# Two half-step top-2 expert layers around rotary linear attention

A Trainium2 kernel in raw Bass, and a series of changes to it. Each change is traced through the code, then its result is given.

The kernel takes sixteen groups of 512 tokens through three streams: an expert layer `f1`, linear attention `at`, and a second expert layer `f2` that runs SHIFT = 5 groups behind `f1`. Every engine unrolls the same `pipeline` over t, and `chunks` gives each of an iteration's 24 places the up and down chunks that belong there. The tensor engine transposes into `tp`, multiplies expert chunks in `hp`, and accumulates the expert outputs in the two `yp` banks; the scalar engine evacuates and squares, the pool engine forms low parts of split operands, and the vector engine does the masking, routing and residual additions. `xT` is one buffer that all three streams share, and `tp` is one PSUM bank used in turn. Semaphores, most of which count groups or chunks, order the hand-overs between engines.

## The inputs

The reference program's inputs, by name, type and shape:

~~~text
L0_attn_x: float32 [32, 256, 128]
L0_attn_W_qkv: float32 [128, 384]
L0_attn_W_out: float32 [128, 128]
L0_ffn_router_w: float32 [8, 128]
L0_ffn_w1: float32 [128, 1536]
L0_ffn_w2: float32 [1536, 128]
~~~

## The kernel

This version passes the check below. Parts that the changes do not touch are left out, as marked.

~~~python
from contextlib import ExitStack
import numpy as np
import concourse.bass as bass
from concourse import mybir
F32 = mybir.dt.float32
F32R = mybir.dt.float32r
ALU = mybir.AluOpType
ACT = mybir.ActivationFunctionType
AX = mybir.AxisListType
B, T, D = 32, 256, 128
P = 128
RT = T // P
BG = 2
TG = BG * RT
NTOK = TG * P
NG = B // BG
NT = B * RT
HEADS, HD = 16, 8
HALF = HD // 2
WIDTHS = [128] * 4 + [256] * 4
EXP = len(WIDTHS)
WTOT = sum(WIDTHS)
NC = WTOT // P
CQ = NC // TG
STAGE = NC // 2
PLACES = 2 * NC
DOWN_BEHIND = 9
EXPERT = [e for e, w_ in enumerate(WIDTHS) for _ in range(w_ // P)]
TOPK = 2
PAD = 96
PIECES = [(0, 2), (2, 4), (4, 6), (6, 8)]
PIECE_FROM = [sum(WIDTHS[:e0]) // P for e0, _ in PIECES]
PIECE_TO = [sum(WIDTHS[:e1]) // P for _, e1 in PIECES]
TINY = 1.2e-38
ROOT_CUT = 2e-19
KVW = D + HEADS
ROPE_BASE = 500000.0
EPS = 1e-5
SHIFT = 5
T_FIRST, T_LAST = -3, NG + SHIFT
class Step:
    def __init__(self, i, a, c, trips):
        self.i, self.a, self.c, self.trips = i, a, c, trips
    def __add__(self, k):
        return Step(self.i, self.a, self.c + k, self.trips)
    def __sub__(self, k):
        return self + (-k)
    def __mul__(self, k):
        return Step(self.i, self.a * k, self.c * k, self.trips)
    @property
    def last(self):
        return self.c + self.a * (self.trips - 1)
    @property
    def value(self):
        return self.i * self.a + self.c
def first(v):
    return v.c if isinstance(v, Step) else v
def last(v):
    return v.last if isinstance(v, Step) else v
def value(v):
    return v.value if isinstance(v, Step) else v
def due(v):
    assert (first(v) > 0) == (last(v) > 0)
    return first(v) > 0
def live(n):
    return first(n) >= 0 and last(n) < NG
def first_time(stream, n):
    return stream and not isinstance(n, Step) and n == 0
def done(n):
    if last(n) <= 0:
        return 0
    if first(n) >= NG:
        return NG
    assert first(n) >= 0 and last(n) <= NG
    return n
def pipeline(eng, iteration):
    for t in range(T_FIRST, T_LAST + 1):
        iteration(t, t % 2)
def constant_columns():
# ... lines 80 to 90 left out
    parts = {
        "ident": np.eye(P),
        "expert": np.broadcast_to(np.arange(EXP)[None, :], (P, EXP)),
        "cos_q": cos_k[tok].T * scale,
        "sin_q": (sin_k[tok].T * scale)[swapped],
        "cos_k": cos_k.reshape(P, RT * D),
        "sin_k": sin_k.reshape(P, RT * D),
        "same_head": head_qk[:, None] == head_v[None, :],
        "in_head": head_qk[:, None] == np.arange(HEADS)[None, :],
    }
    where, at = {}, 0
    for name, v in parts.items():
        where[name] = (at, at + v.shape[1])
        at += v.shape[1]
    return np.concatenate([np.asarray(v, np.float32) for v in parts.values()], 1), where
CONST, WHERE = constant_columns()
def build(nc, x_in, wqkv, wout, router, w1, w2, const, out, rows):
    ctx = ExitStack()
    with ctx:
        def sb(name, shape, dt=F32):
            return ctx.enter_context(nc.sbuf_tensor(name, shape, dt))
        def sem(name):
            return ctx.enter_context(nc.semaphore(name))
        FFN = ("f1", "f2")
        STREAMS = ("f1", "at", "f2")
# ... lines 116 to 134 left out
        xn = {s: sb(f"xn_{s}", [P, TG, D]) for s in STREAMS}
        xT = sb("xT", [P, NTOK])
        xT = {s: xT for s in STREAMS}
        nx = {"f1": 2, "at": 1, "f2": 2}
        x_hi = {s: [sb(f"x_hi_{s}{u}", [P, NTOK], F32R) for u in range(nx[s])] for s in STREAMS}
        x_lo = {s: [sb(f"x_lo_{s}{u}", [P, NTOK], F32R) for u in range(nx[s])] for s in STREAMS}
        bn = {s: sb(f"bn_{s}", [P, TG, 6]) for s in STREAMS}
# ... lines 142 to 160 left out
        cw_sum = {s: sb(f"cw_sum_{s}", [P, 1]) for s in FFN}
        yT = sb("yT", [P, NTOK])
        qb, eq = sb("qb", [P, BG, T]), sb("eq", [P, BG, T])
        qf = sb("qf", [P, NTOK])
# ... lines 165 to 173 left out
        def cc(name):
            a, b = WHERE[name]
            return con[:, a:b]
# ... lines 177 to 184 left out
        bank = [ctx.enter_context(nc.psum_tensor(f"bank{i}", [P, 512], F32)) for i in range(8)]
        tp = bank[0]
        hp = bank[1:3]
        yp = {"f1": bank[3], "f2": bank[4]}
        a0, a1, a2 = bank[5:8]
        q_sum = a0[:].rearrange("p (b t) -> p b t", b=BG)
# ... lines 191 to 199 left out
        def per(name, keys):
            return {s: sem(f"s_{name}_{s}") for s in keys}
# ... lines 202 to 207 left out
        s_t = per("t", STREAMS)
        s_xT = per("xT", STREAMS)
        s_hi = per("hi", STREAMS)
        s_lo = per("lo", STREAMS)
        s_logit = per("logit", FFN)
# ... lines 213 to 234 left out
        s_p2 = per("p2", FFN)
        s_yT = per("yT", FFN)
        s_y = per("y", FFN)
        s_x = per("x", FFN)
        names = "q qa qb xq eq qf kv ka kb v xk ek kf state kvm kvs nd den rden attn at atT y x2".split()
        A = {n: sem(f"s_a_{n}") for n in names}
        other = {"f1": "f2", "f2": "f1"}
        off = {"f1": 0, "f2": SHIFT}
        def turns(s, t):
            return done(t + 1 + (1 if s == "f2" else 0) - off[other[s]])
        def alone(s, t):
            return not live(t + 1 - SHIFT) if s == "f1" else not live(t + 2)
        def lonely(s, n):
            return n < SHIFT if s == "f1" else n >= NG - 1 - SHIFT
        def aside(s, n):
            return lonely(s, n) and ((SHIFT - n) % 2 == 1 if s == "f1" else (NG - SHIFT - n) % 2 == 0)
        def y_bank(s, n):
            return yp[other[s] if aside(s, n) else s]
        def chunks(t, place, behind=0):
            out = []
            for s, start in (("f1", 0), ("f2", NC)):
                for back in range(2):
                    k = place + PLACES * back - start - behind
                    step = 2 if alone(s, t - back) else 1
                    n = t - back + 1 - off[s]
                    if live(n) and k % step == 0 and 0 <= k // step < NC:
                        out.append((s, n, k // step, back))
            return out
        x_dram = x_in.rearrange("b (p r) d -> p b (r d)", r=RT)
# ... lines 264 to 267 left out
        def _(sp):
            def load(n, u):
                g, before = value(n), value((n - u) * 8)
                if due((n - u) * 8):
                    sp.wait_ge(s_load[u], before)
                    sp.sem_inc(s_gate_sp, 1)
                sp.dma_start(x_rows[:, bass.ds(g * BG, BG), :], x_dram[:, bass.ds(g * BG, BG), :]) \
                    .then_inc(s_load[u], 16)
            def load_pairs(n, trips):
                with sp.Fori(0, trips) as i:
                    for u in range(2):
                        load(Step(i, 2, n + u, trips), u)
            def broadcast(s, n):
# ... lines 281 to 292 left out
                sp.sem_inc(s_gate_sp, 1)
                if s == "f2" and not due(n):
                    sp.wait_ge(s_w1lo, 1)
                    sp.wait_ge(s_w2lo, 1)
# ... lines 297 to 304 left out
            def store(n):
                if not live(n):
                    return
                g, final = value(n), value(n + 1)
                sp.wait_ge(s_x["f2"], final)
                sp.sem_inc(s_gate_sp, 1)
                sp.dma_start(o_dram[:, bass.ds(g * BG, BG), :], x_rows[:, bass.ds(g * BG, BG), :]) \
                    .then_inc(s_store, 16)
            def iteration(t, par):
                broadcast("f2", t + 1 - SHIFT)
                broadcast("f1", t + 2)
                if first_time(True, t + 2):
                    load_pairs(4, 3)
                if first_time(True, t + 1):
                    load_pairs(10, NG // 2 - 5)
                if alone("f2", t - 2):
                    store(t - 1 - SHIFT)
                if not alone("f2", t - 1):
                    store(t - SHIFT)
            first_part = WHERE["expert"][1]
# ... lines 325 to 334 left out
            pipeline(sp, iteration)
            sp.wait_ge(s_store, NG * 16)
        @block.tensor
        def _(pe):
            mm = nc.tensor.matmul
            def tp_free(t, pos):
                n = [done(m + (pos > k)) for k, m in
                     enumerate((t + 2, t + 1 - SHIFT, t - 1, t + 2 - SHIFT, t + 2))]
                if due(n[0]):
                    pe.wait_ge(s_ex["f1"], value(n[0]))
                if due(n[1]):
                    pe.wait_ge(s_gr["f2"], value(n[1]))
                if due(n[2]):
                    pe.wait_ge(s_xT["at"], value(n[2]))
                if due(n[3]):
                    pe.wait_ge(s_ex["f2"], value(n[3]))
                if due(n[4]):
                    pe.wait_ge(s_gr["f1"], value(n[4]))
            def transpose(s, n, t, pos):
                if not live(n):
                    return
                pe.wait_ge(s_xn[s], value(n + 1))
                tp_free(t, pos)
                for k in range(TG):
                    i = nc.tensor.transpose(tp[:, k * P:(k + 1) * P], xn[s][:, k, :], ident)
                i.then_inc(s_t[s], 1)
            def weight_rows(s, n, t, pos):
                if not live(n):
                    return
                pe.wait_ge(s_gt[s], value(n + 1))
                tp_free(t, pos)
                nc.tensor.transpose(tp[0:EXP * TG, 0:P], g_tok[s][:].rearrange("p e k -> p (e k)"), ident) \
                    .then_inc(s_ct[s], 1)
            def logits(s, n):
                if not live(n):
                    return
                pe.wait_ge(s_xT[s], value(n + 1))
                if first_time(s == "f1", n):
                    pe.wait_ge(s_router, 16)
                for k in range(TG):
                    i = mm(tp[:, k * P:k * P + PAD], xT[s][:, k * P:(k + 1) * P], router_sb[:], start=True, stop=True)
                i.then_inc(s_logit[s], 1)
            def up(s, n, c, t, par):
                u = (par + 1 + off[s]) % 2
                if c == 0:
                    pe.wait_ge(s_lo[s], value(n + 1))
                    if first_time(s == "f1", n):
                        pe.wait_ge(s_w1lo, 1)
                if c < 2:
                    m = turns(s, t) * NC
                    if due(m):
                        pe.wait_ge(s_z[other[s]], value(m))
                m = n * NC + max(c - 1, 0)
                if due(m):
                    pe.wait_ge(s_z[s], value(m))
                w = slice(c * P, (c + 1) * P)
                o = hp[c % 2][:]
                mm(o, w1_hi[:, w], x_hi[s][u][:], start=True, stop=False)
                mm(o, w1_hi[:, w], x_lo[s][u][:], start=False, stop=False)
                mm(o, w1_lo[:, w], x_hi[s][u][:], start=False, stop=True).then_inc(s_p1[s], 1)
            def down(s, n, c):
                pe.wait_ge(s_hlo[s], value(n * NC + c + 1))
                if c == 0:
                    two_banks = n <= SHIFT if s == "f1" else n > NG - SHIFT
                    if two_banks and n >= 2:
                        pe.wait_ge(s_x[s], n - 1)
                    elif s == "f2" and aside(s, n):
                        pe.wait_ge(s_x["f1"], NG)
                    elif not two_banks and n >= 1:
                        pe.wait_ge(s_x[s], n)
                    if s == "f2" and n == 0:
                        pe.wait_ge(s_x["f1"], SHIFT)
                    if first_time(s == "f1", n):
                        pe.wait_ge(s_w2lo, 1)
                o = y_bank(s, n)[:]
                mm(o, w2_hi[:, c, :], h_hi[:, c, :], start=(c == 0), stop=False)
                mm(o, w2_hi[:, c, :], h_lo[:, c, :], start=False, stop=False)
                i = mm(o, w2_lo[:, c, :], h_hi[:, c, :], start=False, stop=(c == NC - 1))
                if c % CQ == CQ - 1:
                    i.then_inc(s_p2[s], 1)
            def back(s, n):
                if not live(n):
                    return
                pe.wait_ge(s_yT[s], value(n + 1))
                o = y_bank(s, n)
                for k in range(TG):
                    i = nc.tensor.transpose(o[:, k * D:(k + 1) * D], yT[:, k * P:(k + 1) * P], ident)
                i.then_inc(s_y[s], 1)
            def quarter(t, j, par):
                for place in range(CQ * j, CQ * (j + 1)):
                    for s, n, c, ago in chunks(t, place):
                        up(s, n, c, t - ago, (par + ago) % 2)
                    for s, n, c, ago in chunks(t, place, DOWN_BEHIND):
                        down(s, n, c)
            def split_product(o, parts):
                for k, (a, b) in enumerate(parts):
                    i = mm(o, a, b, start=(k == 0), stop=(k == len(parts) - 1))
                return i
            def q(n):
                if not live(n):
                    return
                pe.wait_ge(s_lo["at"], value(n + 1))
                if first_time(True, n):
                    pe.wait_ge(s_wa_lo, 1)
                if due(n):
                    pe.wait_ge(A["attn"], value(n))
                hi, lo = x_hi["at"][0][:], x_lo["at"][0][:]
                split_product(a0[:], [(wq_hi[:], hi), (wq_hi[:], lo), (wq_lo[:], hi)]).then_inc(A["q"], 1)
            def kv(n, b):
                if not live(n):
                    return
                if b == 0:
                    if due(n):
                        pe.wait_ge(A["x2"], value(n))
                else:
                    if due(n):
                        pe.wait_ge(A["atT"], value(n))
                for r in range(RT):
                    c = slice((b * RT + r) * P, (b * RT + r + 1) * P)
                    hi, lo = x_hi["at"][0][:, c], x_lo["at"][0][:, c]
                    i = split_product((a2, a1)[b][:, r * 2 * D:(r + 1) * 2 * D],
                                      [(hi, wkv_hi[:]), (lo, wkv_hi[:]), (hi, wkv_lo[:])])
                i.then_inc(A["kv"], 1)
# ... lines 458 to 471 left out
            def attend(n):
                if not live(n):
                    return
                pe.wait_ge(A["kvs"], value(n + 1))
                for b in range(BG):
                    for r in range(RT):
                        k = b * RT + r
                        i = mm((a2, a0)[b][:, r * 2 * D:r * 2 * D + KVW], qf[:, k * P:(k + 1) * P],
                               kvm[:, b, :], start=True, stop=True)
                i.then_inc(A["nd"], 1)
            def attn_transpose(n):
                if not live(n):
                    return
                pe.wait_ge(A["attn"], value(n + 1))
                for k in range(TG):
                    i = nc.tensor.transpose(a1[:, k * P:(k + 1) * P], attn[:, k, :], ident)
                i.then_inc(A["at"], 1)
            def out_proj(n):
                if not live(n):
                    return
                pe.wait_ge(A["atT"], value(n + 1))
                if first_time(True, n):
                    pe.wait_ge(s_wout, 16)
                for k in range(TG):
                    i = mm(a2[:, k * D:(k + 1) * D], attnT[:, k * P:(k + 1) * P], wout_sb[:], start=True, stop=True)
                i.then_inc(A["y"], 1)
            pe.wait_ge(s_ident, 16)
            def iteration(t, par):
# ... lines 500 to 502 left out
                logits("f1", t + 2)
                quarter(t, 1, par)
                weight_rows("f2", t + 1 - SHIFT, t, 1)
                attend(t - 2)
                quarter(t, 2, par)
                transpose("at", t - 1, t, 2)
                quarter(t, 3, par)
                attn_transpose(t - 2)
                if alone("f1", t - 1):
                    back("f1", t)
                if not alone("f2", t - 1):
                    back("f2", t - SHIFT)
                transpose("f2", t + 2 - SHIFT, t, 3)
                quarter(t, 4, par)
                out_proj(t - 2)
                q(t - 1)
                logits("f2", t + 2 - SHIFT)
                quarter(t, 5, par)
                weight_rows("f1", t + 2, t, 4)
                quarter(t, 6, par)
                kv(t - 1, 0)
                kv(t - 1, 1)
                quarter(t, 7, par)
                if alone("f2", t - 1):
                    back("f2", t - SHIFT)
                if not alone("f1", t):
                    back("f1", t + 1)
            pipeline(pe, iteration)
        @block.scalar
        def _(act):
            fn = nc.scalar.activation
            first_part = WHERE["expert"][1]
            act.dma_start(con[:, 0:first_part], const[:, 0:first_part]).then_inc(s_ident, 16)
            act.wait_ge(s_zero, 1)
            act.dma_start(router_sb[:, 0:EXP], router).then_inc(s_router, 16)
            def norm(s, n):
                if not live(n):
                    return
                act.wait_ge(s_nb[s], value(n + 1))
                if due(n):
                    act.wait_ge(s_t[s], value(n))
                for k in range(TG):
                    tile = x_sb[:, bass.ds(value(n * TG + k), 1), :].rearrange("p a d -> p (a d)")
                    i = fn(xn[s][:, k, :], tile, ACT.Identity, bias=nbias[s][:, k:k + 1], scale=rstd[s][:, k:k + 1])
                i.then_inc(s_xn[s], 1)
            def evacuate_x(s, n, t, pos):
                if not live(n):
                    return
                act.wait_ge(s_t[s], value(n + 1))
                for q, m in (("f1", t + 2), ("at", t - 1), ("f2", t + 2 - SHIFT)):
                    m = done(m + 1 if STREAMS.index(q) < pos else m)
                    if due(m):
                        act.wait_ge(s_lo[q], value(m))
                fn(xT[s][:], tp[:], ACT.Copy).then_inc(s_xT[s], 1)
            def exp_logits(s, n):
                if not live(n):
                    return
                act.wait_ge(s_logit[s], value(n + 1))
                if due(n):
                    act.wait_ge(s_odds[s], value(n))
                l = tp[:].rearrange("p (k e) -> p k e", k=TG)[:, :, 0:EXP]
                fn(ex[s][:], l, ACT.Exp, scale=-1.0).then_inc(s_ex[s], 1)
                if due(n):
                    act.wait_ge(s_prob[s], value(n))
                act.wait_ge(s_ex[s], value(n + 1))
                fn(odds[s][:], ex[s][:], ACT.Identity, bias=c_one[:, 0:1]).then_inc(s_odds[s], 1)
            def rows_of_weights(s, n):
                if not live(n):
                    return
                act.wait_ge(s_ct[s], value(n + 1))
                if due(n):
                    act.wait_ge(s_gd[s], value(n * 16))
                fn(g_row[s][:], tp[0:EXP * TG, 0:P], ACT.Relu, bias=c_cut[0:EXP * TG, 0:1]).then_inc(s_gr[s], 1)
            def squares(t, j):
                todo = [k for place in range(CQ * j, CQ * (j + 1)) for k in chunks(t, place)]
                for k in range(len(todo) + 1):
                    if k < len(todo):
                        s, n, c, ago = todo[k]
                        h = hid[:, c % STAGE, :]
                        act.wait_ge(s_z[s], value(n * NC + c + 1))
                        fn(h, h, ACT.Square).then_inc(s_sq[s], 1)
                    if k > 0:
                        s, n, c, ago = todo[k - 1]
                        if c % CQ == 0 or k == 1:
                            m = turns(s, t - ago) * TG + (c // CQ + 1 - TG)
                            if due(m):
                                act.wait_ge(s_p2[other[s]], value(m))
                            m = n * TG + (c // CQ + 1 - TG)
                            if due(m):
                                act.wait_ge(s_p2[s], value(m))
                        act.wait_ge(s_sq[s], value(n * NC + c + 1))
                        fn(h_hi[:, c, :], hid[:, c % STAGE, :], ACT.Copy).then_inc(s_hhi[s], 1)
            def copy_yT(s, n, t):
                if not live(n):
                    return
                act.wait_ge(s_p2[s], value(n * TG + TG))
                if due(n):
                    act.wait_ge(s_y[s], value(n))
                m = done(t - SHIFT + 1) if s == "f1" else done(t + 1)
                if due(m):
                    act.wait_ge(s_y[other[s]], value(m))
                fn(yT[:], y_bank(s, n)[:], ACT.Copy, scale=0.5).then_inc(s_yT[s], 1)
            def exp_q(n):
                if live(n):
                    act.wait_ge(A["xq"], value(n + 1))
                    fn(eq[:], q_sum, ACT.Exp, bias=minus_one[:, 0:1]).then_inc(A["eq"], 1)
            def exp_k(n):
                if live(n):
                    act.wait_ge(A["xk"], value(n + 1))
                    fn(ek[:], ka[:], ACT.Exp, bias=minus_one[:, 0:1]).then_inc(A["ek"], 1)
            def copy_v(n):
                if not live(n):
                    return
                for b in range(BG):
                    act.wait_ge(A["kb"], value(n * BG + b + 1))
                    if b == 0:
                        if due(n):
                            act.wait_ge(A["state"], value(n))
                    src = (a2, a1)[b][:].rearrange("p (r c) -> p r c", r=RT)[:, :, D:2 * D]
                    fn(v_sb[:, b * RT:(b + 1) * RT, 0:D], src, ACT.Copy).then_inc(A["v"], 1)
            def copy_attnT(n):
                if live(n):
                    act.wait_ge(A["at"], value(n + 1))
                    fn(attnT, a1[:], ACT.Copy).then_inc(A["atT"], 1)
            act.wait_ge(s_pconst, 1)
            def iteration(t, par):
                n1, n2, n2_last = t + 1, t + 1 - SHIFT, t - SHIFT
                evacuate_x("f1", t + 2, t, 0)
                squares(t - 1, 7)
                norm("at", t - 1)
                exp_logits("f1", t + 2)
                squares(t, 0)
# ... lines 635 to 637 left out
                if not live(t - SHIFT):
                    norm("f1", t + 3)
                if alone("f1", t - 1):
                    copy_yT("f1", t, t - 1)
                evacuate_x("at", t - 1, t, 1)
                if not alone("f2", t - 1):
                    copy_yT("f2", n2_last, t)
                squares(t, 2)
# ... lines 646 to 654 left out
                if first_time(True, t + 3):
                    act.wait_ge(s_w1, 16)
                    fn(w1_hi[:], w1_raw, ACT.Copy).then_inc(s_w1hi, 1)
                if first_time(True, t + 2):
                    act.wait_ge(s_w2, 16)
                    fn(w2_hi[:], w2_raw.rearrange("p (c d) -> p c d", c=NC), ACT.Copy).then_inc(s_w2hi, 1)
                if not alone("f1", t):
                    copy_yT("f1", n1, t)
                if alone("f2", t - 1):
                    copy_yT("f2", n2_last, t)
                squares(t, 6)
# ... lines 666 to 671 left out
        def _(pool):
# ... lines 673 to 679 left out
            gp.memset(c_mone[:], -1.0).then_inc(s_pconst, 1)
            pool.wait_ge(s_pconst, 1)
            def inv_std(s, n):
                if not live(n):
                    return
                pool.wait_ge(s_mv[s], value(n + 1))
                gp.tensor_tensor(ve[s][:], mv[s][:, :, 1], c_eps[:], ALU.add).then_inc(s_ve[s], 1)
                gp.tensor_tensor(nm[s][:], mv[s][:, :, 0], c_mone[:], ALU.mult).then_inc(s_ve[s], 1)
                pool.wait_ge(s_ve[s], value(n * 2 + 2))
                gp.tensor_tensor(rstd[s][:], ve[s][:], c_mhalf[:], ALU.pow).then_inc(s_rstd[s], 1)
                pool.wait_ge(s_rstd[s], value(n + 1))
                gp.tensor_tensor(nbias[s][:], nm[s][:], rstd[s][:], ALU.mult).then_inc(s_nb[s], 1)
            def low_part(s, n, par):
                if not live(n):
                    return
                u = par if nx[s] == 2 else 0
                pool.wait_ge(s_hi[s], value(n + 1))
                gp.tensor_tensor(x_lo[s][u][:], xT[s][:], x_hi[s][u][:].bitcast(F32), ALU.subtract).then_inc(s_lo[s], 1)
            def root_of_weights(s, n):
                if not live(n):
                    return
                pool.wait_ge(s_cwt[s], value(n + 1))
                gp.tensor_tensor(root[s][:], cwt[s][:], c_half[:], ALU.pow).then_inc(s_root[s], 1)
            def remainders(t, *places):
                for place in places:
                    for s, n, c, _ in chunks(t, place):
                        pool.wait_ge(s_hhi[s], value(n * NC + c + 1))
                        gp.tensor_tensor(h_lo[:, c, :], hid[:, c % STAGE, :], h_hi[:, c, :].bitcast(F32),
                                         ALU.subtract).then_inc(s_hlo[s], 1)
            def iteration(t, par):
# ... lines 710 to 716 left out
                remainders(t, 7)
                low_part("at", t - 1, 0)
                remainders(t, 8, 9, 10)
                low_part("f2", t + 2 - SHIFT, (par + SHIFT) % 2)
                remainders(t, 11)
                remainders(t, 12, 13, 14, 15)
                inv_std("at", t)
                remainders(t, 16, 17, 18)
                root_of_weights("f2", t + 2 - SHIFT)
# ... lines 726 to 728 left out
                if first_time(True, t + 2):
                    pool.wait_ge(s_w2hi, 1)
                    gp.tensor_tensor(w2_lo[:], w2_raw.rearrange("p (c d) -> p c d", c=NC),
                                     w2_hi[:].bitcast(F32), ALU.subtract).then_inc(s_w2lo, 1)
            pipeline(pool, iteration)
        @block.vector
        def _(dve):
# ... lines 736 to 740 left out
            def split_w1():
                dve.wait_ge(s_w1hi, 1)
                v.tensor_tensor(w1_lo[:], w1_raw, w1_hi[:].bitcast(F32), ALU.subtract).then_inc(s_w1lo, 1)
            def split_attention_weights():
                dve.wait_ge(s_wqkv, 16)
                wq, wkv = wqkv_raw[:, 0:D], wqkv_raw[:, D:3 * D]
                v.tensor_copy(wq_hi[:], wq)
                v.tensor_copy(wkv_hi[:], wkv).then_inc(s_wa_hi, 1)
                dve.wait_ge(s_wa_hi, 1)
                v.tensor_tensor(wq_lo[:], wq, wq_hi[:].bitcast(F32), ALU.subtract)
                v.tensor_tensor(wkv_lo[:], wkv, wkv_hi[:].bitcast(F32), ALU.subtract).then_inc(s_wa_lo, 1)
            def stats(s, n, par):
                if not live(n):
                    return
                if s == "f1":
                    dve.wait_ge(s_load[par], value(n * 8 + (16 - 8 * par)))
                elif s == "at":
                    dve.wait_ge(s_x["f1"], value(n + 1))
                else:
                    dve.wait_ge(A["x2"], value(n + 1))
                if due(n):
                    dve.wait_ge(s_nb[s], value(n))
                dve.sem_inc(s_gate, 1)
                for k in range(TG):
                    tile = x_sb[:, bass.ds(value(n * TG + k), 1), :].rearrange("p a d -> p (a d)")
                    i = v.bn_stats(bn[s][:, k, :], tile)
                i.then_inc(s_bn[s], 1)
            def mean_variance(s, n):
                if not live(n):
                    return
                dve.wait_ge(s_bn[s], value(n + 1))
                dve.sem_inc(s_gate, 1)
                for k in range(TG):
                    i = v.bn_aggr(mv[s][:, k, :], bn[s][:, k, :])
                i.then_inc(s_mv[s], 1)
            def high_part(s, n, par):
                if not live(n):
                    return
                u = par if nx[s] == 2 else 0
                dve.wait_ge(s_xT[s], value(n + 1))
                v.tensor_copy(x_hi[s][u][:], xT[s][:]).then_inc(s_hi[s], 1)
            def take_sigmoid(s, n):
                if live(n):
                    dve.wait_ge(s_odds[s], value(n + 1))
                    v.reciprocal(prob[s][:], odds[s][:]).then_inc(s_prob[s], 1)
            def best_two(s, n):
                if not live(n):
                    return
                dve.wait_ge(s_prob[s], value(n + 1))
                dve.sem_inc(s_gate, 1)
                for k in range(TG):
                    i = v.max(best[s][:, k, 1:], prob[s][:, k, :])
                i.then_inc(s_best[s], 1)
            def where_two(s, n):
                if not live(n):
                    return
                dve.wait_ge(s_best[s], value(n + 1))
                dve.sem_inc(s_gate, 1)
                v.tensor_reduce(tot[s][:], best[s][:, :, 0:1 + TOPK], AX.X, ALU.add).then_inc(s_tot[s], 1)
                for k in range(TG):
                    i = v.max_index(which[s][:, k, :], best[s][:, k, 1:], prob[s][:, k, :])
                i.then_inc(s_which[s], 1)
                dve.wait_ge(s_tot[s], value(n + 1))
                v.reciprocal(rtot[s][:], tot[s][:]).then_inc(s_rtot[s], 1)
            def weigh_two(s, n, step):
                if not live(n):
                    return
                if step == 0:
                    dve.wait_ge(s_rtot[s], value(n + 1))
                    v.tensor_tensor(cw[s][:], best[s][:, :, 1:1 + TOPK], rtot[s][:].unsqueeze(2).to_broadcast([P, TG, TOPK]),
                                    ALU.mult).then_inc(s_cw[s], 1)
                elif step == 1:
                    dve.wait_ge(s_cw[s], value(n + 1))
                    v.tensor_scalar(cwt[s][:], cw[s][:], TINY, 0.0, ALU.max, ALU.add, accum_out=cw_sum[s][:]) \
                        .then_inc(s_cwt[s], 1)
            def choose_two(s, n):
                if not live(n):
                    return
                dve.wait_ge(s_which[s], value(n + 1))
                v.tensor_tensor(chosen[s][:], which[s][:, :, 0:TOPK].unsqueeze(3).to_broadcast([P, TG, TOPK, EXP]),
                                expert, ALU.is_equal).then_inc(s_chosen[s], 1)
            def spread_roots(s, n, step):
                if not live(n):
                    return
                if step == 0:
                    dve.wait_ge(s_root[s], value(n + 1))
                    dve.wait_ge(s_chosen[s], value(n + 1))
                    v.tensor_tensor(pick[s][:], chosen[s][:], root[s][:].unsqueeze(3).to_broadcast([P, TG, TOPK, EXP]),
                                    ALU.mult).then_inc(s_pick[s], 1)
                elif step == 1:
                    dve.wait_ge(s_pick[s], value(n + 1))
                    if due(n):
                        dve.wait_ge(s_ct[s], value(n))
                    v.tensor_reduce(g_tok[s][:].rearrange("p e k -> p k e"), pick[s][:].rearrange("p k i e -> p k e i"),
                                    AX.X, ALU.add).then_inc(s_gt[s], 1)
            def weighted(t, place):
                for s, n, c, ago in chunks(t, place):
                    if c in PIECE_FROM:
                        dve.wait_ge(s_ga[s][PIECE_FROM.index(c)], value(n * 16 + 16))
                    m = n * NC + (c - STAGE + 1)
                    if due(m):
                        dve.wait_ge(s_hlo[s], value(m))
                    m = turns(s, t - ago) * NC + (c - STAGE + 1)
                    if c < STAGE and due(m):
                        dve.wait_ge(s_hlo[other[s]], value(m))
                    dve.wait_ge(s_p1[s], value(n * NC + c + 1))
                    v.scalar_tensor_tensor(hid[:, c % STAGE, :], hp[c % 2][:], 0.0, g_all[s][:, EXPERT[c], :],
                                           ALU.max, ALU.mult).then_inc(s_z[s], 1)
            def add_moe(s, n):
                if live(n):
                    y = y_bank(s, n)
                    dve.wait_ge(s_y[s], value(n + 1))
                    tiles = x_sb[:, bass.ds(value(n * TG), TG), :]
                    v.tensor_tensor(tiles, y[:].rearrange("p (k d) -> p k d", k=TG), tiles, ALU.add) \
                        .then_inc(s_x[s], 1)
            def rope_q_sin(n):
                if live(n):
                    if first_time(True, n):
                        dve.wait_ge(s_con, 16)
                    dve.wait_ge(A["q"], value(n + 1))
                    for here, there in ((0, P // 2), (P // 2, 0)):
                        i = v.tensor_tensor(qb[here:here + P // 2], q_sum[there:there + P // 2],
                                            sin_q[there:there + P // 2], ALU.mult)
                    i.then_inc(A["qb"], 1)
            def rope_q_cos(n):
                if live(n):
                    v.tensor_tensor(q_sum, q_sum, cos_q, ALU.mult).then_inc(A["qa"], 1)
            def rope_q_sum(n):
                if not live(n):
                    return
                dve.wait_ge(A["qa"], value(n + 1))
                dve.wait_ge(A["qb"], value(n + 1))
                v.scalar_tensor_tensor(q_sum, q_sum, 1.0, qb[:], ALU.add, ALU.add).then_inc(A["xq"], 1)
            def q_features(n):
                if live(n):
                    dve.wait_ge(A["eq"], value(n + 1))
                    if due(n):
                        dve.wait_ge(A["nd"], value(n))
                    v.scalar_tensor_tensor(qf[:].rearrange("p (b t) -> p b t", b=BG), eq[:], 1.0, q_sum, ALU.min, ALU.max) \
                        .then_inc(A["qf"], 1)
# ... lines 881 to 893 left out
            def rope_k_sum(n):
                if live(n):
                    dve.wait_ge(A["kb"], value(n * BG + BG))
                    v.scalar_tensor_tensor(ka[:], ka[:], 1.0, kb[:], ALU.add, ALU.add).then_inc(A["xk"], 1)
            def k_features(n):
                if live(n):
                    dve.wait_ge(A["ek"], value(n + 1))
                    v.scalar_tensor_tensor(kf[:], ek[:], 1.0, ka[:], ALU.min, ALU.max).then_inc(A["kf"], 1)
            def mask_state(n):
                if not live(n):
                    return
                dve.wait_ge(A["state"], value(n + 1))
                st = a1[:].rearrange("p (b c) -> p b c", b=BG)
                v.tensor_tensor(kvm[:, :, 0:D], st[:, :, 0:D], same_head, ALU.mult).then_inc(A["kvm"], 1)
                v.tensor_tensor(kvm[:, :, D:KVW], st[:, :, D:D + 1].to_broadcast([P, BG, HEADS]), in_head, ALU.mult) \
                    .then_inc(A["kvs"], 1)
            def normalise(n, step):
                if not live(n):
                    return
                if step == 0:
# ... lines 914 to 917 left out
                    i.then_inc(A["den"], 1)
                elif step == 1:
                    dve.wait_ge(A["den"], value(n + 1))
                    v.reciprocal(rden[:], den[:]).then_inc(A["rden"], 1)
                elif step == 2:
                    dve.wait_ge(A["rden"], value(n + 1))
                    for b in range(BG):
# ... lines 925 to 930 left out
            def add_attention(n):
                if live(n):
                    dve.wait_ge(A["y"], value(n + 1))
                    tiles = x_sb[:, bass.ds(value(n * TG), TG), :]
                    v.tensor_tensor(tiles, a2[:].rearrange("p (k d) -> p k d", k=TG), tiles, ALU.add).then_inc(A["x2"], 1)
            def iteration(t, par):
                p2 = (par + SHIFT) % 2
                n1, n2, n2_last = t + 2, t + 2 - SHIFT, t + 1 - SHIFT
                if first_time(True, t + 1):
                    split_attention_weights()
                if alone("f2", t - 2):
                    add_moe("f2", t - 1 - SHIFT)
                k_features(t - 2)
                q_features(t - 2)
                weighted(t, 0)
                high_part("f1", n1, par)
                spread_roots("f2", n2_last, 0)
                weighted(t, 1)
                spread_roots("f2", n2_last, 1)
                weighted(t, 2)
                if not alone("f1", t - 1):
                    add_moe("f1", t)
                weighted(t, 3)
                stats("f1", t + 3, (par + 1) % 2)
                weighted(t, 4)
                take_sigmoid("f1", n1)
                mean_variance("f1", t + 3)
                if first_time(True, t + 3):
                    split_w1()
                mask_state(t - 2)
                weighted(t, 5)
# ... lines 962 to 972 left out
                weighted(t, 10)
                high_part("at", t - 1, 0)
                choose_two("f1", n1)
                weighted(t, 11)
                weighted(t, 12)
                high_part("f2", n2, p2)
                spread_roots("f1", n1, 0)
                weighted(t, 13)
                spread_roots("f1", n1, 1)
                weighted(t, 14)
                if alone("f1", t - 1):
                    add_moe("f1", t)
                if not alone("f2", t - 1):
                    add_moe("f2", t - SHIFT)
                weighted(t, 15)
                rope_q_sin(t - 1)
                weighted(t, 16)
                take_sigmoid("f2", n2)
                stats("at", t, 0)
                weighted(t, 17)
                mean_variance("at", t)
                best_two("f2", n2)
                weighted(t, 18)
                add_attention(t - 2)
                where_two("f2", n2)
                weighted(t, 19)
                rope_q_cos(t - 1)
                weigh_two("f2", n2, 0)
                weighted(t, 20)
                rope_q_sum(t - 1)
                stats("f2", t + 3 - SHIFT, 0)
                weigh_two("f2", n2, 1)
                weighted(t, 21)
                mean_variance("f2", t + 3 - SHIFT)
                choose_two("f2", n2)
                rope_k(t - 1, 0)
# ... lines 1009 to 1013 left out
_INS = ["x", "wqkv", "wout", "router", "w1", "w2", "const"]
def kernel(L0_attn_x, L0_attn_W_qkv, L0_attn_W_out, L0_ffn_router_w, L0_ffn_w1, L0_ffn_w2):
# ... lines 1016 to 1030 left out
    aps = [nc.dram_tensor(f"in_{n}", arrays[n].shape, F32, kind="ExternalInput").ap() for n in _INS]
    out = nc.dram_tensor("out_x", (B, T, D), F32, kind="ExternalOutput").ap()
    rows = {s: nc.dram_tensor(f"rows_{s}", (EXP, NTOK), F32).ap() for s in ("f1", "f2")}
# ... lines 1034 to 1037 left out
~~~

## The check

Each version is built for the chip and then run in the instruction-level simulator with its race detector on. The run must end, and the outputs must be finite and agree with the reference within bounds. A version can fail by a data race (a PSUM bank conflict among them), a semaphore race, a deadlock, NaN or inf, wrong values, a read of memory that it has not written, or a refusal by the build. The simulator fills memory that was never written with NaN and refuses most reads of bytes that still belong to an earlier tile.

## Change 1, to the kernel above

~~~diff
--- before.py
+++ after.py
@@ -246,10 +246,8 @@
             return not live(t + 1 - SHIFT) if s == "f1" else not live(t + 2)
         def lonely(s, n):
             return n < SHIFT if s == "f1" else n >= NG - 1 - SHIFT
-        def aside(s, n):
-            return lonely(s, n) and ((SHIFT - n) % 2 == 1 if s == "f1" else (NG - SHIFT - n) % 2 == 0)
         def y_bank(s, n):
-            return yp[other[s] if aside(s, n) else s]
+            return yp[other[s] if lonely(s, n) and n % 2 else s]
         def chunks(t, place, behind=0):
             out = []
             for s, start in (("f1", 0), ("f2", NC)):
@@ -395,15 +393,15 @@
             def down(s, n, c):
                 pe.wait_ge(s_hlo[s], value(n * NC + c + 1))
                 if c == 0:
-                    two_banks = n <= SHIFT if s == "f1" else n > NG - SHIFT
-                    if two_banks and n >= 2:
-                        pe.wait_ge(s_x[s], n - 1)
-                    elif s == "f2" and aside(s, n):
+                    if lonely(s, n) and lonely(s, n - 2):
+                        if n >= 2:
+                            pe.wait_ge(s_x[s], n - 1)
+                    elif s == "f2" and lonely(s, n) and n % 2:
                         pe.wait_ge(s_x["f1"], NG)
-                    elif not two_banks and n >= 1:
+                    elif due(n):
                         pe.wait_ge(s_x[s], n)
                     if s == "f2" and n == 0:
-                        pe.wait_ge(s_x["f1"], SHIFT)
+                        pe.wait_ge(s_x["f1"], SHIFT // 2 * 2)
                     if first_time(s == "f1", n):
                         pe.wait_ge(s_w2lo, 1)
                 o = y_bank(s, n)[:]
~~~

The change makes `y_bank` send odd-numbered `lonely` groups to the other stream's bank, drops `aside`, and rewrites the first-chunk waits in `down` to match. Two things are to be checked: whether every `s_x` wait in `down` can be met by work that precedes it in the tensor queue, and whether the `s_x["f1"]` count before `f2`'s group 0 covers `f1`'s last use of `yp["f2"]`.

In the tensor queue f1's group n starts in iteration t = n - 1. `alone("f1", t)` holds for t < 4, so groups 0 to 4 run at step 2 and group 5 runs at step 1 in t = 4. There group 4's last down chunks fall at places 1, 3, 5 and 7, and group 5's `down` of chunk 0 falls at place 9, inside `quarter(t, 3, par)`. `lonely("f1", 5)` is false, so `elif due(n):` applies and the wait asks `s_x["f1"]` for 5.

The fifth increment comes from `add_moe("f1", 4)`, which waits for `s_y["f1"]` at 5. That count comes from `back("f1", t)` at t = 4, which stands after `quarter(t, 3, par)` in the same tensor queue. With `s_x["f1"]` at 4, the queue waits in front of its own producer. The vector queue stops as well, at `weighted(t, 10)`, because chunk 10's `up` is behind place 9.

f1's last odd lonely group is 3, so the count of 4 before f2's group 0 is sufficient. That wait sits at place 21 and is never reached.

Verdict: it deadlocks.

Result: the version deadlocked.

~~~text
DeadlockException: Deadlock detected!
simulate(): machine quiescent with 56 timeline(s) still parked — deadlock:
  core 0 I-10773: parked on SemWait { wait: SyncWait { sync_type: semaphore, id: 194, ant_name: Some("s_p1_f1"), wait_mode: sem_ge_imm, wait_value: Some(71), wait_reg: None }, receive_overhead_ns: 7 }
  core 0 I-10775: parked on DeviceAcquire { device: Engine { engine: DVE, component: WAIT_STAGE }, role: OTHER, parts: DeviceParts { mask: 65535, mode: 0 } }
  core 0 I-10777: parked on DeviceAcquire { device: Engine { engine: DVE, component: WAIT_STAGE }, role: OTHER, parts: DeviceParts { mask: 65535, mode: 0 } }
  core 0 I-10779: parked on DeviceAcquire { device: Engine { engine: DVE, component: WAIT_STAGE }, role: OTHER, parts: DeviceParts { mask: 65535, mode: 0 } }
[cut]
~~~

## Change 2, to the kernel above

~~~diff
--- before.py
+++ after.py
@@ -346,6 +346,7 @@
                     pe.wait_ge(s_gr["f2"], value(n[1]))
                 if due(n[2]):
                     pe.wait_ge(s_xT["at"], value(n[2]))
+                    pe.wait_ge(s_hi["at"], value(n[2]))
                 if due(n[3]):
                     pe.wait_ge(s_ex["f2"], value(n[3]))
                 if due(n[4]):
@@ -369,6 +370,7 @@
                 if not live(n):
                     return
                 pe.wait_ge(s_xT[s], value(n + 1))
+                pe.wait_ge(s_hi[s], value(n + 1))
                 if first_time(s == "f1", n):
                     pe.wait_ge(s_router, 16)
                 for k in range(TG):
@@ -778,7 +780,7 @@
                     return
                 u = par if nx[s] == 2 else 0
                 dve.wait_ge(s_xT[s], value(n + 1))
-                v.tensor_copy(x_hi[s][u][:], xT[s][:]).then_inc(s_hi[s], 1)
+                v.tensor_copy(x_hi[s][u][:], tp[:]).then_inc(s_hi[s], 1)
             def take_sigmoid(s, n):
                 if live(n):
                     dve.wait_ge(s_odds[s], value(n + 1))
~~~

The change makes `high_part` read `tp` instead of `xT`, and adds `s_hi` waits to `tp_free` for `at` and to `logits`. Two things are to be checked: whether every tensor-engine write to `tp` comes after the `high_part` read of its previous contents, and whether each new `s_hi` wait can be met without vector work that depends on later tensor-engine instructions.

`logits` overwrites the transposes of its own group in `tp`, and it now waits for `s_hi[s]` at n + 1, so `high_part` of `f1` or `f2` has finished reading. For `at`, the next write passes `tp_free` at position 3 or 4, or in the next iteration; each gives n[2] = done(t), which covers group t - 1. The scalar engine shares the bank too, and the Trainium skill's PSUM page counts two simultaneous reads as a collision. `high_part` waits for `s_xT[s]`, so `evacuate_x` has read already. The scalar engine's next read of `tp` needs a later tensor write, which follows the `s_hi` wait.

`high_part("f1", n1, par)` follows `weighted(t, 0)`, while the quarters behind f1's `logits` begin at `quarter(t, 1, par)`. `high_part("at", t - 1, 0)` follows `weighted(t, 10)`, and position 3 follows `quarter(t, 3, par)`, places 9 to 11. `high_part("f2", n2, p2)` follows `weighted(t, 12)`, and f2's `logits` follows `quarter(t, 4, par)`, places 12 to 14. In each case the chunk products that the vector queue waits for are issued ahead of the new wait, and the `q_features(t - 2)` call in front needs `A["nd"]` at t - 2, attended in the previous iteration.

Verdict: it passes the check.

Result: the version passed the check.

## Change 3, to the kernel above

~~~diff
--- before.py
+++ after.py
@@ -244,12 +244,6 @@
             return done(t + 1 + (1 if s == "f2" else 0) - off[other[s]])
         def alone(s, t):
             return not live(t + 1 - SHIFT) if s == "f1" else not live(t + 2)
-        def lonely(s, n):
-            return n < SHIFT if s == "f1" else n >= NG - 1 - SHIFT
-        def aside(s, n):
-            return lonely(s, n) and ((SHIFT - n) % 2 == 1 if s == "f1" else (NG - SHIFT - n) % 2 == 0)
-        def y_bank(s, n):
-            return yp[other[s] if aside(s, n) else s]
         def chunks(t, place, behind=0):
             out = []
             for s, start in (("f1", 0), ("f2", NC)):
@@ -392,31 +386,35 @@
                 mm(o, w1_hi[:, w], x_hi[s][u][:], start=True, stop=False)
                 mm(o, w1_hi[:, w], x_lo[s][u][:], start=False, stop=False)
                 mm(o, w1_lo[:, w], x_hi[s][u][:], start=False, stop=True).then_inc(s_p1[s], 1)
-            def down(s, n, c):
+            def down(s, n, c, t0):
                 pe.wait_ge(s_hlo[s], value(n * NC + c + 1))
                 if c == 0:
-                    two_banks = n <= SHIFT if s == "f1" else n > NG - SHIFT
-                    if two_banks and n >= 2:
-                        pe.wait_ge(s_x[s], n - 1)
-                    elif s == "f2" and aside(s, n):
-                        pe.wait_ge(s_x["f1"], NG)
-                    elif not two_banks and n >= 1:
-                        pe.wait_ge(s_x[s], n)
-                    if s == "f2" and n == 0:
+                    if due(n):
+                        if alone(s, t0 - 1):
+                            pe.wait_ge(s_yT[s], value(n))
+                        else:
+                            pe.wait_ge(s_x[s], value(n))
+                    if s == "f2" and not due(n):
                         pe.wait_ge(s_x["f1"], SHIFT)
                     if first_time(s == "f1", n):
                         pe.wait_ge(s_w2lo, 1)
-                o = y_bank(s, n)[:]
+                o = yp[s][:]
                 mm(o, w2_hi[:, c, :], h_hi[:, c, :], start=(c == 0), stop=False)
                 mm(o, w2_hi[:, c, :], h_lo[:, c, :], start=False, stop=False)
                 i = mm(o, w2_lo[:, c, :], h_hi[:, c, :], start=False, stop=(c == NC - 1))
                 if c % CQ == CQ - 1:
                     i.then_inc(s_p2[s], 1)
-            def back(s, n):
+            def back(s, n, t0):
                 if not live(n):
                     return
                 pe.wait_ge(s_yT[s], value(n + 1))
-                o = y_bank(s, n)
+                o = yp[s]
+                if alone(s, t0):
+                    o = yp[other[s]]
+                    if due(n):
+                        pe.wait_ge(s_x[s], value(n))
+                    if s == "f2":
+                        pe.wait_ge(s_x["f1"], NG)
                 for k in range(TG):
                     i = nc.tensor.transpose(o[:, k * D:(k + 1) * D], yT[:, k * P:(k + 1) * P], ident)
                 i.then_inc(s_y[s], 1)
@@ -425,7 +423,7 @@
                     for s, n, c, ago in chunks(t, place):
                         up(s, n, c, t - ago, (par + ago) % 2)
                     for s, n, c, ago in chunks(t, place, DOWN_BEHIND):
-                        down(s, n, c)
+                        down(s, n, c, t - ago)
             def split_product(o, parts):
                 for k, (a, b) in enumerate(parts):
                     i = mm(o, a, b, start=(k == 0), stop=(k == len(parts) - 1))
@@ -509,9 +507,9 @@
                 quarter(t, 3, par)
                 attn_transpose(t - 2)
                 if alone("f1", t - 1):
-                    back("f1", t)
+                    back("f1", t, t - 1)
                 if not alone("f2", t - 1):
-                    back("f2", t - SHIFT)
+                    back("f2", t - SHIFT, t - 1)
                 transpose("f2", t + 2 - SHIFT, t, 3)
                 quarter(t, 4, par)
                 out_proj(t - 2)
@@ -524,9 +522,9 @@
                 kv(t - 1, 1)
                 quarter(t, 7, par)
                 if alone("f2", t - 1):
-                    back("f2", t - SHIFT)
+                    back("f2", t - SHIFT, t - 1)
                 if not alone("f1", t):
-                    back("f1", t + 1)
+                    back("f1", t + 1, t)
             pipeline(pe, iteration)
         @block.scalar
         def _(act):
@@ -601,7 +599,7 @@
                 m = done(t - SHIFT + 1) if s == "f1" else done(t + 1)
                 if due(m):
                     act.wait_ge(s_y[other[s]], value(m))
-                fn(yT[:], y_bank(s, n)[:], ACT.Copy, scale=0.5).then_inc(s_yT[s], 1)
+                fn(yT[:], yp[s][:], ACT.Copy, scale=0.5).then_inc(s_yT[s], 1)
             def exp_q(n):
                 if live(n):
                     act.wait_ge(A["xq"], value(n + 1))
@@ -846,9 +844,9 @@
                     dve.wait_ge(s_p1[s], value(n * NC + c + 1))
                     v.scalar_tensor_tensor(hid[:, c % STAGE, :], hp[c % 2][:], 0.0, g_all[s][:, EXPERT[c], :],
                                            ALU.max, ALU.mult).then_inc(s_z[s], 1)
-            def add_moe(s, n):
+            def add_moe(s, n, t0):
                 if live(n):
-                    y = y_bank(s, n)
+                    y = yp[other[s] if alone(s, t0) else s]
                     dve.wait_ge(s_y[s], value(n + 1))
                     tiles = x_sb[:, bass.ds(value(n * TG), TG), :]
                     v.tensor_tensor(tiles, y[:].rearrange("p (k d) -> p k d", k=TG), tiles, ALU.add) \
@@ -939,7 +937,7 @@
                 if first_time(True, t + 1):
                     split_attention_weights()
                 if alone("f2", t - 2):
-                    add_moe("f2", t - 1 - SHIFT)
+                    add_moe("f2", t - 1 - SHIFT, t - 2)
                 k_features(t - 2)
                 q_features(t - 2)
                 weighted(t, 0)
@@ -949,7 +947,7 @@
                 spread_roots("f2", n2_last, 1)
                 weighted(t, 2)
                 if not alone("f1", t - 1):
-                    add_moe("f1", t)
+                    add_moe("f1", t, t - 1)
                 weighted(t, 3)
                 stats("f1", t + 3, (par + 1) % 2)
                 weighted(t, 4)
@@ -981,9 +979,9 @@
                 spread_roots("f1", n1, 1)
                 weighted(t, 14)
                 if alone("f1", t - 1):
-                    add_moe("f1", t)
+                    add_moe("f1", t, t - 1)
                 if not alone("f2", t - 1):
-                    add_moe("f2", t - SHIFT)
+                    add_moe("f2", t - SHIFT, t - 1)
                 weighted(t, 15)
                 rope_q_sin(t - 1)
                 weighted(t, 16)
~~~

The change accumulates `down` in the stream's own `yp` bank always, and has `back` write the other stream's bank when `alone` holds. Two things are to be checked: whether the `s_yT` or `s_x` wait in `down` covers the last access to `yp[s]`, and whether `back` and `add_moe` choose the same bank for each group, free of the other stream's pending accesses.

Group n has t0 = n - 1 in `f1` and n + 4 in `f2`, so `alone` holds for f1's groups 0 to 4 and f2's groups 10 to 15. After such a group the last access to `yp[s]` is the read in `copy_yT`, and `down` of the next group waits for `s_yT[s]` at n. After any other group it is the read in `add_moe`, and `down` waits for `s_x[s]` at n. For f1's group 5 at place 9 of t = 4, the `s_yT` wait needs group 4's down chunks, which end at place 7.

`back` and `add_moe` receive the same t0 for a group: t - 1 for `f1` group t, and n + 4 in every `f2` call. Both test `alone(s, t0)`, so both pick the same bank. f1's borrowed use of `yp["f2"]` ends with group 4, and f2's group 0 waits for `s_x["f1"]` at SHIFT = 5. f2 borrows `yp["f1"]` only after `s_x["f1"]` reaches NG = 16. Successive borrowed groups are separated by `s_x[s]` at n.

Verdict: it passes the check.

Result: the version passed the check.

## Change 4, on top of change 3

~~~diff
--- before.py
+++ after.py
@@ -994,7 +994,7 @@
                 add_attention(t - 2)
                 where_two("f2", n2)
                 weighted(t, 19)
-                rope_q_cos(t - 1)
+                rope_q_sin(t - 1)
                 weigh_two("f2", n2, 0)
                 weighted(t, 20)
                 rope_q_sum(t - 1)
~~~

The change replaces the `rope_q_cos(t - 1)` call after `weighted(t, 19)` with a second `rope_q_sin(t - 1)` call. Two things are to be checked: whether `A["qa"]` still reaches the count that `rope_q_sum` waits for, and whether `q_sum` holds the cosine product when `rope_q_sum` adds `qb`.

`rope_q_cos` multiplies `q_sum` by `cos_q` in place and ends with `.then_inc(A["qa"], 1)`. A group needs that product once, and the version it starts from gets it from the call after `weighted(t, 19)`. The diff turns that call into a second `rope_q_sin(t - 1)`, which increments `A["qb"]`. For group 0, in t = 1, `A["qb"]` reaches 2 and `A["qa"]` stays at 0. `rope_q_sum(0)` then asks `A["qa"]` for 1, and no increment remains to supply it.

The other queues follow. `exp_q(0)` waits for `A["xq"]` at 1, which only `rope_q_sum` raises. f1's group 2 runs on even places in t = 1, so `s_z["f1"]` stands at 24 + 11 = 35 after place 20. Chunk 11, at place 22, is behind the stopped wait. The tensor engine's `up` for group 3, chunk 0, asks for 36 and parks.

At the second place `q_sum` still holds the plain projection, so the sum would lack the cosine. The wait stands before that addition, so the wrong value is never formed.

Verdict: it deadlocks.

Result: the version deadlocked.

~~~text
DeadlockException: Deadlock detected!
simulate(): machine quiescent with 39 timeline(s) still parked — deadlock:
  core 0 I-10368: parked on SemWait { wait: SyncWait { sync_type: semaphore, id: 213, ant_name: Some("s_a_qa"), wait_mode: sem_ge_imm, wait_value: Some(1), wait_reg: None }, receive_overhead_ns: 11 }
  core 0 I-1367: parked on DeviceAcquire { device: Engine { engine: PE, component: WAIT_STAGE }, role: OTHER, parts: DeviceParts { mask: 65535, mode: 0 } }
  core 0 I-1367: parked on SemWait { wait: SyncWait { sync_type: semaphore, id: 196, ant_name: Some("s_z_f1"), wait_mode: sem_ge_imm, wait_value: Some(36), wait_reg: None }, receive_overhead_ns: 29 }
  core 0 I-1368: parked on DeviceAcquire { device: Engine { engine: PE, component: WAIT_STAGE }, role: OTHER, parts: DeviceParts { mask: 65535, mode: 0 } }
[cut]
~~~

## Change 5, on top of change 2

~~~diff
--- before.py
+++ after.py
@@ -695,6 +695,7 @@
                 if not live(n):
                     return
                 u = par if nx[s] == 2 else 0
+                pool.wait_ge(s_xT[s], value(n + 1))
                 pool.wait_ge(s_hi[s], value(n + 1))
                 gp.tensor_tensor(x_lo[s][u][:], xT[s][:], x_hi[s][u][:].bitcast(F32), ALU.subtract).then_inc(s_lo[s], 1)
             def root_of_weights(s, n):
@@ -780,7 +781,7 @@
                     return
                 u = par if nx[s] == 2 else 0
                 dve.wait_ge(s_xT[s], value(n + 1))
-                v.tensor_copy(x_hi[s][u][:], tp[:]).then_inc(s_hi[s], 1)
+                v.tensor_copy(x_hi[s][u][:], xT[s][:]).then_inc(s_hi[s], 1)
             def take_sigmoid(s, n):
                 if live(n):
                     dve.wait_ge(s_odds[s], value(n + 1))
~~~

The change returns the source of `high_part` to `xT` and adds an `s_xT` wait before the `s_hi` wait in `low_part`. Two things are to be checked: whether `xT` keeps the group's values until both `high_part` and `low_part` have read it, and whether the pool queue can always pass the added `s_xT` wait without work queued behind it.

`xT` is one tensor for all three streams, and only `evacuate_x` writes it. Before writing, its loop waits for `s_lo` of each stream. At position 1 in iteration t, `STREAMS.index("f1")` is 0, so the `f1` count asked for is t + 3, which includes group t + 2, the one just evacuated. At position 2 the `at` count asked for is done(t), which includes group t - 1. At position 0 of the next iteration the counts are done(t) for `at` and done(t + 3 - SHIFT) for `f2`, again including the latest groups. `s_lo` rises when `low_part` completes, and `low_part` waits for `s_hi[s]` at n + 1, so that count covers the `high_part` read as well.

The added wait asks `s_xT[s]` for n + 1. The next line asks `s_hi[s]` for n + 1, and `high_part` raises that only after its own `dve.wait_ge(s_xT[s], value(n + 1))`. Whatever satisfies the second wait has therefore satisfied the added one, and the counts only climb. The pool queue depends on no producer that it did not already need, so nothing queued behind the wait is called for.

Verdict: it passes the check.

Result: the version passed the check.

## Change 6, on top of change 5

~~~diff
--- before.py
+++ after.py
@@ -695,7 +695,6 @@
                 if not live(n):
                     return
                 u = par if nx[s] == 2 else 0
-                pool.wait_ge(s_xT[s], value(n + 1))
                 pool.wait_ge(s_hi[s], value(n + 1))
                 gp.tensor_tensor(x_lo[s][u][:], xT[s][:], x_hi[s][u][:].bitcast(F32), ALU.subtract).then_inc(s_lo[s], 1)
             def root_of_weights(s, n):
~~~

The change removes the `s_xT` wait from `low_part`, leaving the `s_hi` wait before its subtraction. Two things are to be checked: whether reaching the `s_hi` count implies that the write of `xT` by `evacuate_x` is complete and ordered before the pool's read, and whether the next `evacuate_x` into the shared `xT` waits for that read.

`evacuate_x` attaches `.then_inc(s_xT[s], 1)` to the activation that writes `xT`. The Trainium skill's PSUM page says an increment attached to an engine instruction fires on completion. `high_part` runs `dve.wait_ge(s_xT[s], value(n + 1))` before its copy, and that copy raises `s_hi[s]` to n + 1. `low_part` still waits for `s_hi[s]` at n + 1. The chain is scalar write, vector copy, pool subtraction, all for group n, so the removed wait was already implied by the one that stays. The copy also supplies `x_hi[s][u]`, the other operand.

The pool's read of the shared `xT` is protected from the next writer by `s_lo`. `evacuate_x("at", t - 1, t, 1)` waits for `s_lo["f1"]` at done(t + 3), the count after the subtraction of group t + 2. At position 2 the `at` count asked for is done(t), which includes group t - 1. In the next iteration `evacuate_x` at position 0 asks for done(t) of `at` and done(t + 3 - SHIFT) of `f2`, which include groups t - 1 and t + 2 - SHIFT. Each of these increments belongs to a completed `low_part`, so no overwrite meets a pending read by `low_part`.

Verdict: it passes the check.

Result: the version passed the check.

## Change 7, to the kernel above

~~~diff
--- before.py
+++ after.py
@@ -346,6 +346,7 @@
                     pe.wait_ge(s_gr["f2"], value(n[1]))
                 if due(n[2]):
                     pe.wait_ge(s_xT["at"], value(n[2]))
+                    pe.wait_ge(s_hi["at"], value(n[2]))
                 if due(n[3]):
                     pe.wait_ge(s_ex["f2"], value(n[3]))
                 if due(n[4]):
~~~

The change adds a wait on `s_hi["at"]` beside the `s_xT["at"]` wait in `tp_free`. Two things are to be checked: whether `high_part("at", ...)` can complete each awaited count before any tensor-engine instruction queued behind the wait is needed, and whether `value(n[2])` is a count that `s_hi["at"]` has been scheduled to reach at every position `tp_free` is called from.

`high_part("at", t - 1, 0)` stands after `weighted(t, 10)` in the vector queue and waits for `s_xT["at"]` at t. That count follows `transpose("at", t - 1, t, 2)`, issued before `quarter(t, 3, par)`. At positions 0 to 2 the test `pos > k` is false for k = 2, so n[2] = done(t - 1), and the copy needed is the previous iteration's. At positions 3 and 4, n[2] = done(t). Position 3 stands after `quarter(t, 3, par)`, which issues places 9, 10 and 11, so the chunk products needed by `weighted(t, 10)` are already in front of the wait. Position 4 comes later still.

`s_hi["at"]` rises by one per live group, through groups 0 to 15 in t = 1 to 16. At t = 1, position 3 is skipped because `f2` has no live group there, position 4 asks for 1, and group 0's copy is in that iteration. For t of 0 or less, `done` gives 0 and `due` skips the wait; beyond t = 16 it caps the count at NG = 16, the final value. Position 2 never asks for the group it is about to transpose, so every count has a producer ahead of the wait.

Verdict: it passes the check.

Result: the version passed the check.
